# Hand-synchronised two-layer hypergraph convolution: PSUM bank assignment of the aggregation phases and pipeline lags of the middle phase reworked

A Trainium2 kernel in raw Bass, reviewed for correctness before it was run.

## The reference

~~~python
import numpy as np
import jax
import jax.numpy as jnp
def _softmax(x, axis=-1):
    return jax.nn.softmax(x, axis=axis)
def _gelu(x):
    return jax.nn.gelu(x, approximate=True)
def _silu(x):
    return jax.nn.silu(x)
def _sigmoid(x):
    return jax.nn.sigmoid(x)
def _layernorm(x, axis=-1, eps=1e-05):
    m = jnp.mean(x, axis=axis, keepdims=True)
    v = jnp.var(x, axis=axis, keepdims=True)
    return (x - m) / jnp.sqrt(v + eps)
def _scatter_add(tgt, idx, src, axis=0):
    return tgt.at[idx].add(src)
def _segment_sum(src, seg, n):
    return jax.ops.segment_sum(src, seg, n)
kernel_name = 'mk_adj_resnorm_d1_adj_r2_25e19c'
def setup_inputs(seed: int=0):
    np.random.seed(seed)
    _w = jnp.asarray
    def _rec_inputs():
        import jax
        import jax.numpy as jnp
        _gk = jax.random.key(seed)
        x = 7.22e-05 + 1 * jax.random.normal(jax.random.fold_in(_gk, 1), (8, 1024, 256), jnp.float32)
        _a = jax.random.bernoulli(jax.random.fold_in(_gk, 2), 0.015625, (8, 1024, 1024))
        _a = jnp.logical_or(_a, jnp.swapaxes(_a, -1, -2))
        _a = jnp.logical_or(_a, jnp.eye(1024, dtype=bool))
        _af = _a.astype(jnp.float32)
        _af = _af * jax.random.uniform(jax.random.fold_in(_gk, 3), (8, 1024, 1024), jnp.float32, 0.05, 1)
        adj = _af
        return (x, adj)
    x, adj = _rec_inputs()
    def _L0_gnn_setup():
        import jax, jax.numpy as jnp
        import numpy as np
        EPS_LN = 1e-05
        def hypergraph_conv(x, adj, W, b):
            N, C, _ = adj.shape
            H = (adj != 0).astype(x.dtype)
            w = adj.reshape(N, -1)[:, :C]
            xw = jnp.einsum('ncd,hd->nch', x, W)
            Dn = jnp.einsum('nce,ne->nc', H, w)
            Dn = jnp.where(Dn > 0, 1.0 / Dn, 0.0)
            Be = H.sum(axis=1)
            Be = jnp.where(Be > 0, 1.0 / Be, 0.0)
            m = Be[:, :, None] * jnp.einsum('nce,nch->neh', H, xw)
            out = Dn[:, :, None] * jnp.einsum('nce,neh->nch', H, m)
            return out + b
        def layer_norm(x, g, b):
            mu = jnp.mean(x, axis=-1, keepdims=True)
            var = jnp.var(x, axis=-1, keepdims=True)
            return (x - mu) * jax.lax.rsqrt(var + EPS_LN) * g + b
        key = jax.random.key(seed)
        ks = jax.random.split(key, 4)
        N, C, Din, Dh, Dout = (16, 512, 256, 512, 256)
        x = jax.random.normal(ks[0], (N, C, Din), dtype=jnp.float32)
        adj = jax.random.uniform(ks[1], (N, C, C), dtype=jnp.float32, minval=0.1, maxval=1.0)
        W1 = jax.random.normal(ks[2], (Dh, Din), dtype=jnp.float32) * (1.0 / np.sqrt(Din))
        b1 = jnp.zeros((Dh,), dtype=jnp.float32)
        gamma = jnp.ones((Dh,), dtype=jnp.float32)
        beta = jnp.zeros((Dh,), dtype=jnp.float32)
        W2 = jax.random.normal(ks[3], (Dout, Dh), dtype=jnp.float32) * (1.0 / np.sqrt(Dh))
        b2 = jnp.zeros((Dout,), dtype=jnp.float32)
        return {'x': x, 'adj': adj, 'W1': W1, 'b1': b1, 'gamma': gamma, 'beta': beta, 'W2': W2, 'b2': b2}
    _L0_gnn_all = _L0_gnn_setup()
    _L0_gnn_in = {k: v for k, v in _L0_gnn_all.items() if k in ('W1', 'b1', 'gamma', 'beta', 'W2', 'b2')}
    del _L0_gnn_all
    return {'x': x, 'adj': adj, 'L0_gnn_W1': _L0_gnn_in['W1'], 'L0_gnn_b1': _L0_gnn_in['b1'], 'L0_gnn_gamma': _L0_gnn_in['gamma'], 'L0_gnn_beta': _L0_gnn_in['beta'], 'L0_gnn_W2': _L0_gnn_in['W2'], 'L0_gnn_b2': _L0_gnn_in['b2']}
def reference(x, adj, L0_gnn_W1, L0_gnn_b1, L0_gnn_gamma, L0_gnn_beta, L0_gnn_W2, L0_gnn_b2):
    import jax
    import jax.numpy as jnp
    def _L0_gnn_ref(x, adj, W1, b1, gamma, beta, W2, b2):
        import jax, jax.numpy as jnp
        import numpy as np
        EPS_LN = 1e-05
        def hypergraph_conv(x, adj, W, b):
            N, C, _ = adj.shape
            H = (adj != 0).astype(x.dtype)
            w = adj.reshape(N, -1)[:, :C]
            xw = jnp.einsum('ncd,hd->nch', x, W)
            Dn = jnp.einsum('nce,ne->nc', H, w)
            Dn = jnp.where(Dn > 0, 1.0 / Dn, 0.0)
            Be = H.sum(axis=1)
            Be = jnp.where(Be > 0, 1.0 / Be, 0.0)
            m = Be[:, :, None] * jnp.einsum('nce,nch->neh', H, xw)
            out = Dn[:, :, None] * jnp.einsum('nce,neh->nch', H, m)
            return out + b
        def layer_norm(x, g, b):
            mu = jnp.mean(x, axis=-1, keepdims=True)
            var = jnp.var(x, axis=-1, keepdims=True)
            return (x - mu) * jax.lax.rsqrt(var + EPS_LN) * g + b
        h = jax.nn.relu(hypergraph_conv(x, adj, W1, b1))
        h = layer_norm(h, gamma, beta)
        y = hypergraph_conv(h, adj, W2, b2)
        return y + x
    x = _layernorm(x + _L0_gnn_ref(x, adj, L0_gnn_W1, L0_gnn_b1, L0_gnn_gamma, L0_gnn_beta, L0_gnn_W2, L0_gnn_b2), axis=-1)
    return x
_drawn_inputs = setup_inputs
def setup_inputs(seed=0):
    import zlib
    import numpy as np
    out = dict(_drawn_inputs(seed))
    spreads = {'L0_gnn_b1': (0.0, 0.1),
     'L0_gnn_gamma': (1.0, 0.2),
     'L0_gnn_beta': (0.0, 0.1),
     'L0_gnn_b2': (0.0, 0.1)}
    factors = {}
    for name, (base, spread) in spreads.items():
        noise = np.random.default_rng([zlib.crc32(name.encode()), seed]).standard_normal(out[name].shape)
        drawn = base * np.exp(spread * noise) if base else spread * noise
        out[name] = jnp.asarray(drawn.astype(out[name].dtype))
    for name, factor in factors.items():
        out[name] = (out[name] * factor).astype(out[name].dtype)
    return out
~~~

## The kernel before

This version passed the check below.

~~~python
from contextlib import ExitStack
import concourse.bass as bass
from concourse import mybir
P = 128
F32 = mybir.dt.float32
F32R = mybir.dt.float32r
BF16 = mybir.dt.bfloat16
ALU = mybir.AluOpType
ACT = mybir.ActivationFunctionType
EPS = 1e-5
SLOTS = 4
BANK = 512
T_LAG = 4
Q_LAG = 5
def graph_kernel(nc: bass.Bass, x, adj, w1t, b1, gamma, beta, w2t, b2, out):
    N, C, D = x.shape
    DH = w1t.shape[1]
    K = C // P
    DB = D // P
    HB = DH // P
    CH = C // BANK
    PAIRS = K // 2
    assert C == K * P and D * 2 == BANK and DH == BANK and K == 8 and SLOTS * 2 == K and N >= 3
    adj_rows = adj.rearrange("n (p k) e -> n p k e", k=K)
    x_rows = x.rearrange("n (p k) d -> n p k d", k=K)
    out_rows = out.rearrange("n (p k) d -> n p k d", k=K)
    with ExitStack() as ctx:
        def sb(name, shape, dt=F32):
            return ctx.enter_context(nc.sbuf_tensor(name, shape, dt))
        def sem(name):
            return ctx.enter_context(nc.semaphore(name))
        adj_sb = sb("adj_sb", [P, SLOTS, C])
        H = sb("H", [P, K, C], F32R)
        HT = sb("HT", [P, K, C], F32R)
        x_sb = sb("x_sb", [P, K, D])
        resid = sb("resid", [P, K, D])
        feat = sb("feat", [P, K, 2 * D], F32R)
        mid = sb("mid", [P, K, 2 * D], F32R)
        shared = nc.sbuf_base
        vT = sb("vT", [P, 2, DB, C], F32R)
        H16 = nc.alloc_sbuf_tensor_at("H16", [P, K, C], BF16, offset=shared)
        hid = sb("hid", [P, K, DH])
        hidT = sb("hidT", [P, 2, 2, HB, P], F32R)
        w1p = sb("w1p", [P, 2, DB, DH], F32R)
        w2p = sb("w2p", [P, HB, 2 * D], F32R)
        w_row = sb("w_row", [P, C])
        b1_row = sb("b1_row", [P, DH])
        b2_row = sb("b2_row", [P, D])
        bw_row = sb("bw_row", [P, D])
        ident = sb("ident", [P, P])
        ident16 = sb("ident16", [P, P], BF16)
        scaled_lo = sb("scaled_lo", [P, 2, D])
        add_lo = sb("add_lo", [P, 2, D])
        whole = sb("whole", [P, 2, D])
        gcol = sb("gcol", [P, HB])
        bcol = sb("bcol", [P, HB])
        half = sb("half", [P, K])
        count = sb("count", [P, K])
        count1 = sb("count1", [P, K])
        binv = sb("binv", [P, K])
        dsum = sb("dsum", [P, K])
        dsafe = sb("dsafe", [P, K])
        drec = sb("drec", [P, K])
        dinv = sb("dinv", [P, K])
        stats = sb("stats", [P, K, 6])
        mv = sb("mv", [P, K, 2])
        veps = sb("veps", [P, K])
        rstd = sb("rstd", [P, K])
        stats2 = sb("stats2", [P, K, 6])
        mv2 = sb("mv2", [P, K, 2])
        veps2 = sb("veps2", [P, K])
        rstd2 = sb("rstd2", [P, K])
        banks = [ctx.enter_context(nc.psum_tensor(f"bank{i}", [P, BANK], F32)) for i in range(8)]
        w1_raw = resid[:, 0:4, :].rearrange("p a d -> p (a d)").rearrange("p (b h) -> p b h", b=DB)
        w2_raw = resid[:, 4:8, :]
        beta_cols = hid[:, 0, :].rearrange("p (b m) -> p b m", b=HB)
        ssum = hid[:, 0:K // 2, :].rearrange("p a (b d) -> p (a b) d", d=D)
        prod_junk = hid[:, 6:8, :].rearrange("p a h -> p (a h)")
        adj_in = [sem(f"adj_in{i}") for i in range(SLOTS)]
        x_in, w_in, weights_in = sem("x_in"), sem("w_in"), sem("weights_in")
        y_out = [sem(f"y_out{i}") for i in range(PAIRS)]
        ident_zero, ident_set, half_set = sem("ident_zero"), sem("ident_set"), sem("half_set")
        w_hi, w_lo, w2_scaled, beta_set = sem("w_hi"), sem("w_lo"), sem("w2_scaled"), sem("beta_set")
        bw_done, bw_set = sem("bw_done"), sem("bw_set")
        h16_set, h_even, h_odd = sem("h16_set"), sem("h_even"), sem("h_odd")
        ht_done, ht_set = sem("ht_done"), sem("ht_set")
        x_hi, x_lo, resid_set = sem("x_hi"), sem("x_lo"), sem("resid_set")
        count_set, binv_set = sem("count_set"), sem("binv_set")
        dsum_set, dsafe_set, drec_set, dinv_set = sem("dsum_set"), sem("dsafe_set"), sem("drec_set"), sem("dinv_set")
        u_done, v_done, z_done, tT_done = sem("u_done"), sem("v_done"), sem("z_done"), sem("tT_done")
        q_done, p_done, s_done = sem("q_done"), sem("p_done"), sem("s_done")
        u_scaled, u_whole, u_hi, u_lo = sem("u_scaled"), sem("u_whole"), sem("u_hi"), sem("u_lo")
        p_scaled, p_whole, p_hi, p_lo = sem("p_scaled"), sem("p_whole"), sem("p_hi"), sem("p_lo")
        v_hi, v_lo = sem("v_hi"), sem("v_lo")
        z_set, relu_set, bn_set, mv_set = sem("z_set"), sem("relu_set"), sem("bn_set"), sem("mv_set")
        veps_set, rstd_set, t_set = sem("veps_set"), sem("rstd_set"), sem("t_set")
        tT_hi, tT_lo = sem("tT_hi"), sem("tT_lo")
        q_copied, q_beta, q_whole, q_hi, q_lo = (sem("q_copied"), sem("q_beta"), sem("q_whole"),
                                                 sem("q_hi"), sem("q_lo"))
        s_scaled, s_resid, s_set = sem("s_scaled"), sem("s_resid"), sem("s_set")
        bn2_set, mv2_set, veps2_set, rstd2_set, y_set = (sem("bn2_set"), sem("mv2_set"),
                                                         sem("veps2_set"), sem("rstd2_set"), sem("y_set"))
        EARLY = K - 2
        P_ORDER = ([(j, range(EARLY)) for j in range(4)] + [(j, range(EARLY, K)) for j in range(4)]
                   + [(j, range(K)) for j in range(4, K)])
        def over_graphs(eng, body):
            body(0, True, False)
            with eng.Fori(0, N - 2) as m:
                body(m + 1, False, False)
            body(N - 1, False, True)
        block = ctx.enter_context(nc.Block())
        @block.sync
        def _(sp):
            def load_adj(n, k):
                sp.dma_start(adj_sb[:, k % SLOTS, :], adj_rows[n, :, k, :]).then_inc(adj_in[k % SLOTS], 16)
            def store_result(n):
                for i in range(PAIRS):
                    sp.wait_ge(y_set, n * K + 2 * i + 2)
                    sp.dma_start(out_rows[n, :, 2 * i:2 * i + 2, :],
                                 ssum[:, 2 * i:2 * i + 2, :]).then_inc(y_out[i], 16)
            for k in range(SLOTS):
                load_adj(0, k)
            sp.dma_start(x_sb[:], x_rows[0]).then_inc(x_in, 16)
            for k in range(SLOTS, K):
                sp.wait_ge(h16_set, k - SLOTS + 1)
                load_adj(0, k)
            def graph(n, first, last):
                if not last:
                    for k in range(SLOTS):
                        sp.wait_ge(h16_set, n * K + K - SLOTS + k + 1)
                        load_adj(n + 1, k)
                    sp.wait_ge(dsum_set, (n + 1) * K)
                    sp.dma_start(w_row[:], adj[n + 1, 0, :].partition_broadcast(P)).then_inc(w_in, 16)
                if not first:
                    store_result(n - 1)
                if not last:
                    for k in range(SLOTS, K):
                        sp.wait_ge(h16_set, (n + 1) * K + k - SLOTS + 1)
                        load_adj(n + 1, k)
                        if k == SLOTS + 1:
                            sp.wait_ge(resid_set, 2 * (n + 1))
                            sp.dma_start(x_sb[:], x_rows[n + 1]).then_inc(x_in, 16)
                else:
                    store_result(n)
            over_graphs(sp, graph)
            for i in range(PAIRS):
                sp.wait_ge(y_out[i], 16 * N)
        @block.scalar
        def _(act):
            act.dma_start(w1_raw, w1t.rearrange("(b p) h -> p b h", p=P)).then_inc(weights_in, 16)
            act.dma_start(w2_raw, w2t.rearrange("(b p) d -> p b d", p=P)).then_inc(weights_in, 16)
            act.dma_start(w_row[:], adj[0, 0, :].partition_broadcast(P)).then_inc(w_in, 16)
            act.dma_start(b1_row[:], b1.partition_broadcast(P)).then_inc(weights_in, 16)
            act.dma_start(b2_row[:], b2.partition_broadcast(P)).then_inc(weights_in, 16)
            act.dma_start(gcol[:], gamma).then_inc(weights_in, 16)
            act.dma_start(bcol[:], beta).then_inc(weights_in, 16)
            def odd_h(n, k):
                act.wait_ge(h16_set, n * K + k + 1)
                nc.scalar.activation(H[:, k, :], H16[:, k, :], ACT.Copy).then_inc(h_odd, 1)
            def x_high(n, i):
                if i == 0:
                    act.wait_ge(x_in, 16 * (n + 1))
                nc.scalar.activation(feat[:, 2 * i:2 * i + 2, 0:D], x_sb[:, 2 * i:2 * i + 2, :],
                                     ACT.Copy).then_inc(x_hi, 1)
            for k in (1, 3):
                odd_h(0, k)
            for i in range(PAIRS):
                x_high(0, i)
            for k in (5, 7):
                odd_h(0, k)
            act.wait_ge(weights_in, 96)
            nc.scalar.activation(w1p[:, 0], w1_raw, ACT.Copy).then_inc(w_hi, 1)
            def graph(n, first, last):
                def store_ht(j):
                    act.wait_ge(ht_done, n * K + j + 1)
                    nc.scalar.activation(HT[:, j, :], banks[4 + j % 2][:, :].bitcast(BF16), ACT.Copy,
                                         accum_out=count[:, j:j + 1]).then_inc(ht_set, 1)
                if not first:
                    act.wait_ge(s_done, n * K)
                    act.wait_ge(binv_set, n * K)
                store_ht(0)
                store_ht(1)
                for j in range(K):
                    act.wait_ge(u_done, n * K + j + 1)
                    act.wait_ge(binv_set, n * K + j + 1)
                    if j >= 2:
                        act.wait_ge(u_whole, n * K + j - 1)
                    elif not first:
                        act.wait_ge(s_resid, n * K)
                    nc.scalar.activation(scaled_lo[:, j % 2, :], banks[6 + j % 2][:, D:2 * D], ACT.Copy,
                                         scale=binv[:, j:j + 1]).then_inc(u_scaled, 1)
                    act.wait_ge(u_whole, n * K + j + 1)
                    nc.scalar.activation(mid[:, j, 0:D], whole[:, j % 2, :], ACT.Copy).then_inc(u_hi, 1)
                    if j + 2 < K:
                        store_ht(j + 2)
                if first:
                    act.wait_ge(w2_scaled, HB)
                    nc.scalar.activation(w2p[:, :, 0:D], w2_raw, ACT.Copy).then_inc(w_hi, 1)
                for g in range(DB * CH):
                    h, b = g // DB, g % DB
                    act.wait_ge(v_done, n * DB * CH + g + 1)
                    nc.scalar.activation(vT[:, 0, b, h * BANK:(h + 1) * BANK], banks[g][:, :],
                                         ACT.Copy).then_inc(v_hi, 1)
                for step in range(K + Q_LAG + 1):
                    j = step - Q_LAG - 1
                    if 0 <= j:
                        act.wait_ge(q_done, n * K + j + 1)
                        if j >= 2:
                            act.wait_ge(q_beta, n * K + j - 1)
                        nc.scalar.activation(scaled_lo[:, j % 2, :], banks[2 + j % 2][:, D:2 * D],
                                             ACT.Copy).then_inc(q_copied, 1)
                    if step < K:
                        act.wait_ge(z_set, n * K + step + 1)
                        nc.scalar.activation(hid[:, step, :], hid[:, step, :], ACT.Relu).then_inc(relu_set, 1)
                    i = step - T_LAG
                    if 0 <= i < K:
                        act.wait_ge(tT_done, n * K + i + 1)
                        if i >= 2:
                            act.wait_ge(q_done, n * K + i - 1)
                        nc.scalar.activation(hidT[:, i % 2, 0].rearrange("p b m -> p (b m)"), banks[i % 2][:, :],
                                             ACT.Copy).then_inc(tT_hi, 1)
                    if 0 <= j:
                        act.wait_ge(q_whole, n * K + j + 1)
                        nc.scalar.activation(feat[:, j, 0:D], whole[:, j % 2, :], ACT.Copy).then_inc(q_hi, 1)
                for j in range(K):
                    act.wait_ge(p_done, n * K + j + 1)
                    if j < 2:
                        act.wait_ge(q_beta, n * K + K)
                    else:
                        act.wait_ge(p_whole, n * K + j - 1)
                    nc.scalar.activation(scaled_lo[:, j % 2, :], banks[4 + j % 4][:, D:2 * D], ACT.Copy,
                                         scale=binv[:, j:j + 1]).then_inc(p_scaled, 1)
                    act.wait_ge(p_whole, n * K + j + 1)
                    nc.scalar.activation(mid[:, j, 0:D], whole[:, j % 2, :], ACT.Copy).then_inc(p_hi, 1)
                if not last:
                    odd_h(n + 1, 1)
                    odd_h(n + 1, 3)
                    odd_h(n + 1, 5)
                for j in range(K):
                    act.wait_ge(s_done, n * K + j + 1)
                    if j < 2:
                        act.wait_ge(p_whole, n * K + K)
                    else:
                        act.wait_ge(s_resid, n * K + j - 1)
                    nc.scalar.activation(scaled_lo[:, j % 2, :], banks[j % 4][:, D:2 * D], ACT.Copy,
                                         scale=dinv[:, j:j + 1]).then_inc(s_scaled, 1)
                    if not last:
                        if j == 0:
                            odd_h(n + 1, 7)
                        elif j <= PAIRS:
                            x_high(n + 1, j - 1)
            over_graphs(act, graph)
        @block.gpsimd
        def _(pool):
            nc.gpsimd.memset(ident[:], 0.0).then_inc(ident_zero, 1)
            nc.gpsimd.memset(ident16[:], 0.0).then_inc(ident_zero, 1)
            nc.gpsimd.memset(half[:], -0.5).then_inc(half_set, 1)
            pool.wait_ge(ident_zero, 2)
            for m in (ident, ident16):
                nc.gpsimd.affine_select(out=m[:], in_=m[:], compare_op=ALU.not_equal, fill=1.0, base=0,
                                        pattern=[[-1, P]], channel_multiplier=1).then_inc(ident_set, 1)
            pool.wait_ge(half_set, 1)
            def output_power(n, group, size):
                lo = group % (K // size) * size if size < K else 0
                pool.wait_ge(veps2_set, n + 1 + (group if size < K else 0))
                nc.gpsimd.tensor_tensor(rstd2[:, lo:lo + size], veps2[:, lo:lo + size], half[:, 0:size],
                                        ALU.pow).then_inc(rstd2_set, 1)
            def graph(n, first, last):
                for j in range(K):
                    pool.wait_ge(u_hi, n * K + j + 1)
                    nc.gpsimd.tensor_tensor(mid[:, j, D:2 * D], whole[:, j % 2, :], mid[:, j, 0:D].bitcast(F32),
                                            ALU.subtract).then_inc(u_lo, 1)
                if not first:
                    output_power(n - 1, 0, K)
                for step in range(K + Q_LAG + 1):
                    j = step - Q_LAG - 1
                    if 0 <= j:
                        pool.wait_ge(q_copied, n * K + j + 1)
                        if j >= 2:
                            pool.wait_ge(q_whole, n * K + j - 1)
                        elif not first:
                            pool.wait_ge(s_set, n * K)
                        nc.gpsimd.tensor_tensor(add_lo[:, j % 2, :], scaled_lo[:, j % 2, :], bw_row[:],
                                                ALU.add).then_inc(q_beta, 1)
                    if 2 <= step <= K and step % 2 == 0:
                        i = step // 2 - 1
                        pool.wait_ge(veps_set, n * PAIRS + i + 1)
                        nc.gpsimd.tensor_tensor(rstd[:, 2 * i:2 * i + 2], veps[:, 2 * i:2 * i + 2], half[:, 0:2],
                                                ALU.pow).then_inc(rstd_set, 1)
                    if 0 <= j:
                        pool.wait_ge(q_hi, n * K + j + 1)
                        nc.gpsimd.tensor_tensor(feat[:, j, D:2 * D], whole[:, j % 2, :],
                                                feat[:, j, 0:D].bitcast(F32), ALU.subtract).then_inc(q_lo, 1)
                for j in range(K):
                    pool.wait_ge(p_hi, n * K + j + 1)
                    nc.gpsimd.tensor_tensor(mid[:, j, D:2 * D], whole[:, j % 2, :], mid[:, j, 0:D].bitcast(F32),
                                            ALU.subtract).then_inc(p_lo, 1)
                pool.wait_ge(resid_set, 2 * (n + 1))
                for j in range(K):
                    pool.wait_ge(s_scaled, n * K + j + 1)
                    if j < 2:
                        pool.wait_ge(q_whole, n * K + K)
                    else:
                        pool.wait_ge(s_set, n * K + j - 1)
                    nc.gpsimd.tensor_tensor(add_lo[:, j % 2, :], scaled_lo[:, j % 2, :], resid[:, j, :],
                                            ALU.add).then_inc(s_resid, 1)
                    if last and j % 2 and j > 1:
                        output_power(n, j // 2 - 1, 2)
                if last:
                    output_power(n, PAIRS - 1, 2)
            over_graphs(pool, graph)
        @block.vector
        def _(dve):
            def set_h16(n, k):
                dve.wait_ge(adj_in[k % SLOTS], 16 * (2 * n + k // SLOTS + 1))
                nc.vector.tensor_scalar(H16[:, k, :], adj_sb[:, k % SLOTS, :], 0.0, None,
                                        ALU.not_equal).then_inc(h16_set, 1)
            def even_h(n, k):
                dve.wait_ge(h16_set, n * K + k + 1)
                nc.vector.tensor_copy(H[:, k, :], H16[:, k, :]).then_inc(h_even, 1)
            def x_low(n, i):
                dve.wait_ge(x_hi, n * PAIRS + i + 1)
                nc.vector.tensor_tensor(feat[:, 2 * i:2 * i + 2, D:2 * D], x_sb[:, 2 * i:2 * i + 2, :],
                                        feat[:, 2 * i:2 * i + 2, 0:D].bitcast(F32), ALU.subtract).then_inc(x_lo, 1)
            for k in range(SLOTS):
                set_h16(0, k)
                if k % 2 == 0:
                    even_h(0, k)
            for i in range(PAIRS):
                x_low(0, i)
            for k in range(SLOTS, K):
                set_h16(0, k)
                if k % 2 == 0:
                    even_h(0, k)
            dve.wait_ge(weights_in, 96)
            for b in range(HB):
                nc.vector.tensor_copy(beta_cols[:, b, :], bcol[:, b:b + 1].to_broadcast([P, P])).then_inc(beta_set, 1)
            dve.wait_ge(w_hi, 1)
            nc.vector.tensor_tensor(w1p[:, 1], w1_raw, w1p[:, 0].bitcast(F32), ALU.subtract).then_inc(w_lo, 1)
            def output_stats(n, j):
                dve.wait_ge(s_set, n * K + j + 1)
                nc.vector.bn_stats(stats2[:, j, :], ssum[:, j, :]).then_inc(bn2_set, 1)
            def output_aggregate(j):
                nc.vector.bn_aggr(mv2[:, j, :], stats2[:, j, :]).then_inc(mv2_set, 1)
            def output_epsilon(n, lo, size):
                dve.wait_ge(mv2_set, n * K + lo + size)
                nc.vector.tensor_scalar(veps2[:, lo:lo + size], mv2[:, lo:lo + size, 1], EPS, None,
                                        ALU.add).then_inc(veps2_set, 1)
            def output_pair(n, i, powers):
                dve.wait_ge(rstd2_set, powers)
                for j in (2 * i, 2 * i + 1):
                    nc.vector.tensor_scalar(ssum[:, j, :], ssum[:, j, :], mv2[:, j, 0:1], rstd2[:, j:j + 1],
                                            ALU.subtract, ALU.mult).then_inc(y_set, 1)
            def graph(n, first, last):
                def combine(j, scaled, done, bank):
                    dve.wait_ge(scaled, n * K + j + 1)
                    nc.vector.scalar_tensor_tensor(whole[:, j % 2, :], bank[:, 0:D], binv[:, j:j + 1],
                                                   scaled_lo[:, j % 2, :], ALU.mult, ALU.add).then_inc(done, 1)
                def row_sum(k):
                    if k > 0:
                        dve.wait_ge(dsum_set, n * K + k)
                    (dve.wait_ge(h_odd, n * PAIRS + k // 2 + 1) if k % 2
                     else dve.wait_ge(h_even, n * PAIRS + k // 2 + 1))
                    nc.vector.tensor_tensor_reduce(out=prod_junk, in0=H[:, k, :].bitcast(F32), in1=w_row[:],
                                                   scale=1.0, scalar=0.0, op0=ALU.mult, op1=ALU.add,
                                                   accum_out=dsum[:, k:k + 1]).then_inc(dsum_set, 1)
                if not first:
                    dve.wait_ge(tT_done, n * K)
                    dve.wait_ge(p_lo, n * K)
                dve.wait_ge(w_in, 16 * (n + 1))
                for j in range(K):
                    dve.wait_ge(ht_set, n * K + j + 1)
                    nc.vector.tensor_scalar(count1[:, j:j + 1], count[:, j:j + 1], 1.0, None,
                                            ALU.max).then_inc(count_set, 1)
                    dve.wait_ge(count_set, n * K + j + 1)
                    nc.vector.reciprocal(binv[:, j:j + 1], count1[:, j:j + 1]).then_inc(binv_set, 1)
                    if j < K - 2:
                        row_sum(j)
                    if j >= 2:
                        dve.wait_ge(u_lo, n * K + j - 1)
                    combine(j, u_scaled, u_whole, banks[6 + j % 2])
                def v_low(g):
                    h, b = g // DB, g % DB
                    dve.wait_ge(v_hi, n * DB * CH + g + 1)
                    nc.vector.tensor_tensor(vT[:, 1, b, h * BANK:(h + 1) * BANK], banks[g][:, :],
                                            vT[:, 0, b, h * BANK:(h + 1) * BANK].bitcast(F32),
                                            ALU.subtract).then_inc(v_lo, 1)
                if first:
                    dve.wait_ge(bw_done, 1)
                    nc.vector.tensor_copy(bw_row[:], banks[0][:, 0:D]).then_inc(bw_set, 1)
                    for b in range(HB):
                        nc.vector.tensor_scalar(w2_raw[:, b, :], w2_raw[:, b, :], gcol[:, b:b + 1], None,
                                                ALU.mult).then_inc(w2_scaled, 1)
                    dve.wait_ge(w2_scaled, HB)
                    dve.wait_ge(w_hi, 2)
                    nc.vector.tensor_tensor(w2p[:, :, D:2 * D], w2_raw, w2p[:, :, 0:D].bitcast(F32),
                                            ALU.subtract).then_inc(w_lo, 1)
                if not first:
                    for j in range(K):
                        if j > 0:
                            dve.wait_ge(bn2_set, (n - 1) * K + j)
                        output_stats(n - 1, j)
                        if j > 0:
                            output_aggregate(j - 1)
                    dve.wait_ge(bn2_set, n * K)
                row_sum(K - 2)
                if not first:
                    output_aggregate(K - 1)
                    output_epsilon(n - 1, 0, K)
                v_low(0)
                row_sum(K - 1)
                dve.wait_ge(dsum_set, (n + 1) * K)
                nc.vector.scalar_tensor_tensor(dsafe[:], dsum[:], 0.0, dsum[:], ALU.is_le,
                                               ALU.max).then_inc(dsafe_set, 1)
                dve.wait_ge(dsafe_set, n + 1)
                nc.vector.reciprocal(drec[:], dsafe[:]).then_inc(drec_set, 1)
                dve.wait_ge(drec_set, n + 1)
                nc.vector.scalar_tensor_tensor(dinv[:], dsum[:], 0.0, drec[:], ALU.is_gt,
                                               ALU.mult).then_inc(dinv_set, 1)
                if not first:
                    output_pair(n - 1, 0, n)
                v_low(1)
                if not first:
                    output_pair(n - 1, 1, n)
                    output_pair(n - 1, 2, n)
                v_low(2)
                if not first:
                    output_pair(n - 1, 3, n)
                v_low(3)
                dve.wait_ge(dinv_set, n + 1)
                def t_low(j):
                    dve.wait_ge(tT_hi, n * K + j + 1)
                    nc.vector.tensor_tensor(hidT[:, j % 2, 1].rearrange("p b m -> p (b m)"), banks[j % 2][:, :],
                                            hidT[:, j % 2, 0].rearrange("p b m -> p (b m)").bitcast(F32),
                                            ALU.subtract).then_inc(tT_lo, 1)
                for step in range(K + Q_LAG + 1):
                    if 0 < step <= K:
                        dve.wait_ge(relu_set, n * K + step)
                        nc.vector.bn_stats(stats[:, step - 1, :], hid[:, step - 1, :]).then_inc(bn_set, 1)
                        dve.wait_ge(bn_set, n * K + step)
                    if step < K:
                        if step < PAIRS and not first:
                            dve.wait_ge(y_out[step], 16 * n)
                        dve.wait_ge(z_done, n * K + step + 1)
                        nc.vector.scalar_tensor_tensor(hid[:, step, :], banks[4 + step % 4][:, :],
                                                       dinv[:, step:step + 1], b1_row[:],
                                                       ALU.mult, ALU.add).then_inc(z_set, 1)
                    elif step < K + T_LAG:
                        t_low(step - T_LAG)
                    if 0 < step <= K:
                        j = step - 1
                        nc.vector.bn_aggr(mv[:, j, :], stats[:, j, :]).then_inc(mv_set, 1)
                        if j % 2:
                            dve.wait_ge(mv_set, n * K + j + 1)
                            nc.vector.tensor_scalar(veps[:, j - 1:j + 1], mv[:, j - 1:j + 1, 1], EPS, None,
                                                    ALU.add).then_inc(veps_set, 1)
                    j = step - Q_LAG - 1
                    if 0 <= j:
                        dve.wait_ge(q_beta, n * K + j + 1)
                        if j < 2:
                            dve.wait_ge(u_lo, n * K + K)
                        else:
                            dve.wait_ge(q_lo, n * K + j - 1)
                        nc.vector.tensor_tensor(whole[:, j % 2, :], banks[2 + j % 2][:, 0:D], add_lo[:, j % 2, :],
                                                ALU.add).then_inc(q_whole, 1)
                    if T_LAG <= step < K:
                        t_low(step - T_LAG)
                    j = step - T_LAG + 1
                    if 0 <= j < K:
                        dve.wait_ge(rstd_set, n * PAIRS + j // 2 + 1)
                        nc.vector.tensor_scalar(hid[:, j, :], hid[:, j, :], mv[:, j, 0:1], rstd[:, j:j + 1],
                                                ALU.subtract, ALU.mult).then_inc(t_set, 1)
                def residual(i):
                    b = slice(i * K // 2, (i + 1) * K // 2)
                    nc.vector.scalar_tensor_tensor(resid[:, b, :], x_sb[:, b, :], 2.0,
                                                   b2_row[:].unsqueeze(1).to_broadcast([P, K // 2, D]),
                                                   ALU.mult, ALU.add).then_inc(resid_set, 1)
                if not first:
                    dve.wait_ge(s_resid, n * K)
                residual(0)
                if not last:
                    dve.wait_ge(z_done, n * K + K)
                    set_h16(n + 1, 0)
                dve.wait_ge(q_lo, n * K + K)
                for j in range(K):
                    if j >= 2:
                        dve.wait_ge(p_lo, n * K + j - 1)
                    combine(j, p_scaled, p_whole, banks[4 + j % 4])
                    if j == 0:
                        residual(1)
                    if not last and j + 1 < K:
                        set_h16(n + 1, j + 1)
                if not last:
                    dve.wait_ge(p_done, n * K + K)
                    even_h(n + 1, 0)
                    even_h(n + 1, 2)
                    even_h(n + 1, 4)
                for j in range(K):
                    if last and j > 0:
                        dve.wait_ge(bn2_set, n * K + j)
                    dve.wait_ge(s_resid, n * K + j + 1)
                    nc.vector.scalar_tensor_tensor(ssum[:, j, :], banks[j % 4][:, 0:D], dinv[:, j:j + 1],
                                                   add_lo[:, j % 2, :], ALU.mult, ALU.add).then_inc(s_set, 1)
                    if not last:
                        if j == 0:
                            even_h(n + 1, 6)
                        elif 2 <= j < 2 + PAIRS:
                            x_low(n + 1, j - 2)
                    else:
                        if j > 0:
                            output_aggregate(j - 1)
                        if j > 0 and j % 2 == 0:
                            output_epsilon(n, j - 2, 2)
                        output_stats(n, j)
                        if j >= 4 and j % 2 == 0:
                            output_pair(n, j // 2 - 2, N - 1 + j // 2 - 1)
                if last:
                    output_pair(n, PAIRS - 2, N - 1 + PAIRS - 1)
                    dve.wait_ge(bn2_set, n * K + K)
                    output_aggregate(K - 1)
                    output_epsilon(n, K - 2, 2)
                    output_pair(n, PAIRS - 1, N - 1 + PAIRS)
            over_graphs(dve, graph)
        @block.tensor
        def _(pe):
            pe.wait_ge(ident_set, 2)
            def graph(n, first, last):
                def transpose_h(j):
                    if j >= 2:
                        pe.wait_ge(ht_set, n * K + j - 1)
                    elif j == 0 and not first:
                        pe.wait_ge(p_whole, n * K)
                    for k in range(K):
                        if j == 0:
                            pe.wait_ge(h16_set, n * K + k + 1)
                        mm = nc.tensor.transpose(banks[4 + j % 2][:, :].bitcast(BF16)[:, k * P:(k + 1) * P],
                                                 H16[:, k, j * P:(j + 1) * P], ident16[:])
                    mm.then_inc(ht_done, 1)
                transpose_h(0)
                transpose_h(1)
                pe.wait_ge(x_lo, PAIRS * (n + 1))
                pe.wait_ge(h_even, PAIRS * (n + 1))
                pe.wait_ge(h_odd, PAIRS * (n + 1))
                for j in range(K):
                    if j >= 2:
                        pe.wait_ge(u_whole, n * K + j - 1)
                    for k in range(K):
                        mm = nc.tensor.matmul(banks[6 + j % 2][:, :], H[:, k, j * P:(j + 1) * P], feat[:, k, :],
                                              start=(k == 0), stop=(k == K - 1))
                    mm.then_inc(u_done, 1)
                    if j + 2 < K:
                        transpose_h(j + 2)
                if first:
                    pe.wait_ge(beta_set, HB)
                    pe.wait_ge(weights_in, 96)
                    for b in range(HB):
                        mm = nc.tensor.matmul(banks[0][:, 0:D], beta_cols[:, b, :], w2_raw[:, b, :],
                                              start=(b == 0), stop=(b == HB - 1))
                    mm.then_inc(bw_done, 1)
                if not first:
                    pe.wait_ge(s_set, n * K)
                else:
                    pe.wait_ge(bw_set, 1)
                for g in range(DB * CH):
                    h, b = g // DB, g % DB
                    for k in range(K):
                        for part in range(2):
                            if g == 0:
                                pe.wait_ge((u_hi, u_lo)[part], n * K + k + 1)
                                pe.wait_ge(ht_set, n * K + k + 1)
                            mm = nc.tensor.matmul(banks[g][:, :], mid[:, k, part * D + b * P:part * D + (b + 1) * P],
                                                  HT[:, k, h * BANK:(h + 1) * BANK],
                                                  start=(k == 0 and part == 0), stop=(k == K - 1 and part == 1))
                    mm.then_inc(v_done, 1)
                if first:
                    pe.wait_ge(w_lo, 2)
                for step in range(K + Q_LAG):
                    j = step
                    if j < K:
                        if j % 4 == 0:
                            pe.wait_ge(v_lo, n * DB * CH + (j // 4 + 1) * DB)
                        if j >= 4:
                            pe.wait_ge(z_set, n * K + j - 3)
                        for b in range(DB):
                            for part in range(2):
                                for wpart in range(2):
                                    mm = nc.tensor.matmul(banks[4 + j % 4][:, :], vT[:, part, b, j * P:(j + 1) * P],
                                                          w1p[:, wpart, b, :], start=(b + part + wpart == 0),
                                                          stop=(b + part + wpart == DB + 1))
                        mm.then_inc(z_done, 1)
                    j = step - T_LAG
                    if 0 <= j < K:
                        pe.wait_ge(t_set, n * K + j + 1)
                        if j >= 2:
                            pe.wait_ge(tT_lo, n * K + j - 1)
                        for b in range(HB):
                            mm = nc.tensor.transpose(banks[j % 2][:, b * P:(b + 1) * P],
                                                     hid[:, j, b * P:(b + 1) * P], ident[:])
                        mm.then_inc(tT_done, 1)
                    j = step - Q_LAG
                    if 0 <= j:
                        pe.wait_ge(tT_lo, n * K + j + 1)
                        if j >= 2:
                            pe.wait_ge(q_whole, n * K + j - 1)
                        for b in range(HB):
                            for part in range(2):
                                mm = nc.tensor.matmul(banks[2 + j % 2][:, :], hidT[:, j % 2, part, b, :],
                                                      w2p[:, b, :], start=(b + part == 0), stop=(b + part == HB))
                        mm.then_inc(q_done, 1)
                for j, blocks in P_ORDER:
                    for k in blocks:
                        if j < 2:
                            pe.wait_ge(q_lo, n * K + k + 1)
                        if k == 0 and j >= 4:
                            pe.wait_ge(p_whole, n * K + j - 3)
                        mm = nc.tensor.matmul(banks[4 + j % 4][:, :], H[:, k, j * P:(j + 1) * P],
                                              feat[:, k, :], start=(k == 0), stop=(k == K - 1))
                        if k == K - 1:
                            mm.then_inc(p_done, 1)
                for j, blocks in P_ORDER:
                    for k in blocks:
                        if j < 2:
                            pe.wait_ge(p_lo, n * K + k + 1)
                        if k == 0 and j >= 4:
                            pe.wait_ge(s_set, n * K + j - 3)
                        mm = nc.tensor.matmul(banks[j % 4][:, :], HT[:, k, j * P:(j + 1) * P],
                                              mid[:, k, :], start=(k == 0), stop=(k == K - 1))
                        if k == K - 1:
                            mm.then_inc(s_done, 1)
            over_graphs(pe, graph)
def kernel(**inputs):
    import numpy as np
    import concourse.bacc as bacc
    from concourse.bass_utils import run_bass_kernel_spmd
    laid_out = {
        "x": inputs["x"], "adj": inputs["adj"],
        "w1t": np.asarray(inputs["L0_gnn_W1"]).T, "b1": inputs["L0_gnn_b1"],
        "gamma": np.asarray(inputs["L0_gnn_gamma"]).reshape(-1, P).T,
        "beta": np.asarray(inputs["L0_gnn_beta"]).reshape(-1, P).T,
        "w2t": np.asarray(inputs["L0_gnn_W2"]).T, "b2": inputs["L0_gnn_b2"],
    }
    nc = bacc.Bacc("TRN2", target_bir_lowering=False, num_devices=1)
    arrays, args = {}, []
    for name, value in laid_out.items():
        a = np.ascontiguousarray(value)
        arrays[f"in_{name}"] = a
        args.append(nc.dram_tensor(f"in_{name}", a.shape, mybir.dt.from_np(a.dtype), kind="ExternalInput").ap())
    shape = arrays["in_x"].shape
    args.append(nc.dram_tensor("out_0", shape, F32, kind="ExternalOutput").ap())
    graph_kernel(nc, *args)
    result = run_bass_kernel_spmd(nc, [arrays], core_ids=[0])
    return result.results[0]["out_0"]
~~~

## The change

The change spreads the second layer's two aggregation phases over all eight PSUM banks instead of four each. The first uses banks 4 to 7 and then 0 to 3, and the second uses bank `j` for output block `j`, so most waits for a bank to drain can go. It also lengthens the transpose and projection lags by one step. The VectorE order inside each step is rearranged so that a layer-norm statistic is no longer consumed right after it is issued. The guards at the head of the next graph become per-bank waits on `s_set`.

~~~diff
--- before.py
+++ after.py
@@ -9,10 +9,10 @@
 ACT = mybir.ActivationFunctionType
 EPS = 1e-5
 SLOTS = 4
 BANK = 512
-T_LAG = 4
-Q_LAG = 5
+T_LAG = 5
+Q_LAG = 6
 def graph_kernel(nc: bass.Bass, x, adj, w1t, b1, gamma, beta, w2t, b2, out):
     N, C, D = x.shape
     DH = w1t.shape[1]
     K = C // P
@@ -227,9 +227,9 @@
                     if j < 2:
                         act.wait_ge(q_beta, n * K + K)
                     else:
                         act.wait_ge(p_whole, n * K + j - 1)
-                    nc.scalar.activation(scaled_lo[:, j % 2, :], banks[4 + j % 4][:, D:2 * D], ACT.Copy,
+                    nc.scalar.activation(scaled_lo[:, j % 2, :], banks[(4 + j) % 8][:, D:2 * D], ACT.Copy,
                                          scale=binv[:, j:j + 1]).then_inc(p_scaled, 1)
                     act.wait_ge(p_whole, n * K + j + 1)
                     nc.scalar.activation(mid[:, j, 0:D], whole[:, j % 2, :], ACT.Copy).then_inc(p_hi, 1)
                 if not last:
@@ -241,9 +241,9 @@
                     if j < 2:
                         act.wait_ge(p_whole, n * K + K)
                     else:
                         act.wait_ge(s_resid, n * K + j - 1)
-                    nc.scalar.activation(scaled_lo[:, j % 2, :], banks[j % 4][:, D:2 * D], ACT.Copy,
+                    nc.scalar.activation(scaled_lo[:, j % 2, :], banks[j][:, D:2 * D], ACT.Copy,
                                          scale=dinv[:, j:j + 1]).then_inc(s_scaled, 1)
                     if not last:
                         if j == 0:
                             odd_h(n + 1, 7)
@@ -281,10 +281,10 @@
                         elif not first:
                             pool.wait_ge(s_set, n * K)
                         nc.gpsimd.tensor_tensor(add_lo[:, j % 2, :], scaled_lo[:, j % 2, :], bw_row[:],
                                                 ALU.add).then_inc(q_beta, 1)
-                    if 2 <= step <= K and step % 2 == 0:
-                        i = step // 2 - 1
+                    if 3 <= step <= K + 1 and step % 2:
+                        i = (step - 3) // 2
                         pool.wait_ge(veps_set, n * PAIRS + i + 1)
                         nc.gpsimd.tensor_tensor(rstd[:, 2 * i:2 * i + 2], veps[:, 2 * i:2 * i + 2], half[:, 0:2],
                                                 ALU.pow).then_inc(rstd_set, 1)
                     if 0 <= j:
@@ -433,12 +433,15 @@
                     nc.vector.tensor_tensor(hidT[:, j % 2, 1].rearrange("p b m -> p (b m)"), banks[j % 2][:, :],
                                             hidT[:, j % 2, 0].rearrange("p b m -> p (b m)").bitcast(F32),
                                             ALU.subtract).then_inc(tT_lo, 1)
                 for step in range(K + Q_LAG + 1):
-                    if 0 < step <= K:
-                        dve.wait_ge(relu_set, n * K + step)
-                        nc.vector.bn_stats(stats[:, step - 1, :], hid[:, step - 1, :]).then_inc(bn_set, 1)
-                        dve.wait_ge(bn_set, n * K + step)
+                    j = step - T_LAG + 1
+                    if 0 <= j < K:
+                        dve.wait_ge(rstd_set, n * PAIRS + j // 2 + 1)
+                        nc.vector.tensor_scalar(hid[:, j, :], hid[:, j, :], mv[:, j, 0:1], rstd[:, j:j + 1],
+                                                ALU.subtract, ALU.mult).then_inc(t_set, 1)
+                    if 1 < step <= K + 1:
+                        dve.wait_ge(bn_set, n * K + step - 1)
                     if step < K:
                         if step < PAIRS and not first:
                             dve.wait_ge(y_out[step], 16 * n)
                         dve.wait_ge(z_done, n * K + step + 1)
@@ -446,15 +449,18 @@
                                                        dinv[:, step:step + 1], b1_row[:],
                                                        ALU.mult, ALU.add).then_inc(z_set, 1)
                     elif step < K + T_LAG:
                         t_low(step - T_LAG)
-                    if 0 < step <= K:
-                        j = step - 1
+                    if 1 < step <= K + 1:
+                        j = step - 2
                         nc.vector.bn_aggr(mv[:, j, :], stats[:, j, :]).then_inc(mv_set, 1)
                         if j % 2:
                             dve.wait_ge(mv_set, n * K + j + 1)
                             nc.vector.tensor_scalar(veps[:, j - 1:j + 1], mv[:, j - 1:j + 1, 1], EPS, None,
                                                     ALU.add).then_inc(veps_set, 1)
+                    if 0 < step <= K:
+                        dve.wait_ge(relu_set, n * K + step)
+                        nc.vector.bn_stats(stats[:, step - 1, :], hid[:, step - 1, :]).then_inc(bn_set, 1)
                     j = step - Q_LAG - 1
                     if 0 <= j:
                         dve.wait_ge(q_beta, n * K + j + 1)
                         if j < 2:
@@ -464,13 +470,8 @@
                         nc.vector.tensor_tensor(whole[:, j % 2, :], banks[2 + j % 2][:, 0:D], add_lo[:, j % 2, :],
                                                 ALU.add).then_inc(q_whole, 1)
                     if T_LAG <= step < K:
                         t_low(step - T_LAG)
-                    j = step - T_LAG + 1
-                    if 0 <= j < K:
-                        dve.wait_ge(rstd_set, n * PAIRS + j // 2 + 1)
-                        nc.vector.tensor_scalar(hid[:, j, :], hid[:, j, :], mv[:, j, 0:1], rstd[:, j:j + 1],
-                                                ALU.subtract, ALU.mult).then_inc(t_set, 1)
                 def residual(i):
                     b = slice(i * K // 2, (i + 1) * K // 2)
                     nc.vector.scalar_tensor_tensor(resid[:, b, :], x_sb[:, b, :], 2.0,
                                                    b2_row[:].unsqueeze(1).to_broadcast([P, K // 2, D]),
@@ -484,9 +485,9 @@
                 dve.wait_ge(q_lo, n * K + K)
                 for j in range(K):
                     if j >= 2:
                         dve.wait_ge(p_lo, n * K + j - 1)
-                    combine(j, p_scaled, p_whole, banks[4 + j % 4])
+                    combine(j, p_scaled, p_whole, banks[(4 + j) % 8])
                     if j == 0:
                         residual(1)
                     if not last and j + 1 < K:
                         set_h16(n + 1, j + 1)
@@ -498,9 +499,9 @@
                 for j in range(K):
                     if last and j > 0:
                         dve.wait_ge(bn2_set, n * K + j)
                     dve.wait_ge(s_resid, n * K + j + 1)
-                    nc.vector.scalar_tensor_tensor(ssum[:, j, :], banks[j % 4][:, 0:D], dinv[:, j:j + 1],
+                    nc.vector.scalar_tensor_tensor(ssum[:, j, :], banks[j][:, 0:D], dinv[:, j:j + 1],
                                                    add_lo[:, j % 2, :], ALU.mult, ALU.add).then_inc(s_set, 1)
                     if not last:
                         if j == 0:
                             even_h(n + 1, 6)
@@ -527,10 +528,10 @@
             def graph(n, first, last):
                 def transpose_h(j):
                     if j >= 2:
                         pe.wait_ge(ht_set, n * K + j - 1)
-                    elif j == 0 and not first:
-                        pe.wait_ge(p_whole, n * K)
+                    elif not first:
+                        pe.wait_ge(s_set, (n - 1) * K + 5 + j)
                     for k in range(K):
                         if j == 0:
                             pe.wait_ge(h16_set, n * K + k + 1)
                         mm = nc.tensor.transpose(banks[4 + j % 2][:, :].bitcast(BF16)[:, k * P:(k + 1) * P],
@@ -543,8 +544,10 @@
                 pe.wait_ge(h_odd, PAIRS * (n + 1))
                 for j in range(K):
                     if j >= 2:
                         pe.wait_ge(u_whole, n * K + j - 1)
+                    elif not first:
+                        pe.wait_ge(s_set, (n - 1) * K + 7 + j)
                     for k in range(K):
                         mm = nc.tensor.matmul(banks[6 + j % 2][:, :], H[:, k, j * P:(j + 1) * P], feat[:, k, :],
                                               start=(k == 0), stop=(k == K - 1))
                     mm.then_inc(u_done, 1)
@@ -556,11 +559,9 @@
                     for b in range(HB):
                         mm = nc.tensor.matmul(banks[0][:, 0:D], beta_cols[:, b, :], w2_raw[:, b, :],
                                               start=(b == 0), stop=(b == HB - 1))
                     mm.then_inc(bw_done, 1)
-                if not first:
-                    pe.wait_ge(s_set, n * K)
-                else:
+                if first:
                     pe.wait_ge(bw_set, 1)
                 for g in range(DB * CH):
                     h, b = g // DB, g % DB
                     for k in range(K):
@@ -610,21 +611,19 @@
                 for j, blocks in P_ORDER:
                     for k in blocks:
                         if j < 2:
                             pe.wait_ge(q_lo, n * K + k + 1)
-                        if k == 0 and j >= 4:
-                            pe.wait_ge(p_whole, n * K + j - 3)
-                        mm = nc.tensor.matmul(banks[4 + j % 4][:, :], H[:, k, j * P:(j + 1) * P],
+                        mm = nc.tensor.matmul(banks[(4 + j) % 8][:, :], H[:, k, j * P:(j + 1) * P],
                                               feat[:, k, :], start=(k == 0), stop=(k == K - 1))
                         if k == K - 1:
                             mm.then_inc(p_done, 1)
                 for j, blocks in P_ORDER:
                     for k in blocks:
                         if j < 2:
                             pe.wait_ge(p_lo, n * K + k + 1)
-                        if k == 0 and j >= 4:
-                            pe.wait_ge(s_set, n * K + j - 3)
-                        mm = nc.tensor.matmul(banks[j % 4][:, :], HT[:, k, j * P:(j + 1) * P],
+                        if k == 0 and j in (2, 3):
+                            pe.wait_ge(p_whole, n * K + 5 + j)
+                        mm = nc.tensor.matmul(banks[j][:, :], HT[:, k, j * P:(j + 1) * P],
                                               mid[:, k, :], start=(k == 0), stop=(k == K - 1))
                         if k == K - 1:
                             mm.then_inc(s_done, 1)
             over_graphs(pe, graph)
~~~

## The check

The check is the build for the chip, then a run in the instruction-level simulator with its race detector on. The run must end, and the outputs must be finite and agree with the reference within bounds. The ways it can end:

A. it passes
B. a data race: two accesses to the same memory (SBUF, PSUM or DRAM) that nothing orders, a PSUM bank conflict among them
C. a semaphore race: a wait that different increments can meet, or an increment or clear that is not ordered with a wait and can change what the wait sees
D. deadlock or hang: instructions wait on each other for ever, whether the build finds the cycle, the simulator stops, or the run times out
E. NaN or inf turns up in an output or on the way
F. wrong values: finite, but they differ from the reference by more than the check allows
G. a read of memory that was never written or still holds another tile's data, or an access out of bounds
H. the build refuses the kernel: no space, an operand or instruction that the hardware rules do not allow, or a check of the builder such as low-precision accumulation
I. the chip stops the program with an error

## The review, before the run

Below, P is the `p_done` phase and S is the `s_done` phase. K = 8, EARLY = 6, and counts are relative to `n * K`.

**P into banks 4..7, then 0..3.**
- Blocks 0 to 3 overwrite banks that held z 4 to 7. PE has waited for `t_set` 8 before the last transpose, and VectorE issues that after `z_set` 8. Safe.
- Blocks 4 and 5 take banks 0 and 1, last used by the hid transposes. PE waits for `tT_lo` 8 before Q 7, and `tT_lo` follows the ScalarE read. Safe.
- Blocks 6 and 7 take banks 2 and 3, last used by Q 6 and Q 7. The `range(EARLY, K)` blocks wait for `q_lo` 8, which follows `q_whole` 8. Safe.

**S into banks 0..7.** Banks 0 to 3 now hold P 4 to 7, so S block `j` below 4 needs `p_whole` at 5+j before its first matmul.
- j = 2 and 3: `pe.wait_ge(p_whole, n * K + 5 + j)` gives 7 and 8. Correct.
- j = 1 needs 6. S 0 has already run k = 0..5 and waited for `p_lo` 6. `p_lo` follows `p_hi`, which follows `p_whole`. Safe.
- j = 4 to 7 need P 0 to 3 drained. The k = 6, 7 blocks of S 0 have waited for `p_lo` 8. Safe.
- j = 0 needs 5. Its first matmul has k = 0 and `start=True`. The only wait in front of it is `pe.wait_ge(p_lo, n * K + k + 1)`, which is `p_lo` 1. That shows P 0 was consumed and says nothing of P 4. The waits for `p_lo` 2 to 6 come only after bank 0 has been written.

No other path supplies the order. PE no longer waits on `p_whole` in the P phase, because the old `k == 0 and j >= 4` guard is gone. `p_lo` 1 reaches back only through `p_hi` 1 and `p_whole` 1. `combine(4, ...)` waits for `p_scaled` 5 and `p_lo` 3, and neither holds PE back.

So two reads of bank 0 are unordered against S 0's first write. One is ScalarE's copy of `banks[(4 + j) % 8][:, D:2 * D]` at j = 4. The other is VectorE's combine of `banks[0][:, 0:D]`. In the old version P used banks 4 to 7 and S used 0 to 3, so `p_lo` 1 was enough there.

Timing gives some slack: 24 matmuls of P 5 to 7 lie between. VectorE, however, has `residual(1)` and several `set_h16` calls before combine 4, and `set_h16(n + 1, 4)` also waits on a DMA. Slack is not an order. The Trainium skill's PSUM page says that a TensorE write meeting another engine's access in the same bank and quadrant is an error.

**Head of the next graph.**
- `pe.wait_ge(s_set, (n - 1) * K + 5 + j)` protects banks 4 and 5.
- The `7 + j` waits protect banks 6 and 7. The second equals `n * K`, so it replaces the removed wait before the v matmuls. Safe.

**Lags (T_LAG 5, Q_LAG 6).**
- `veps` pair i is issued at VectorE step 2i+3. Pool takes it at steps 3, 5, 7, 9, and `t_set(2i)` uses it at step 2i+4.
- Transpose `j` runs at PE step j+5, after `t_set(j)` at VectorE step j+4.
- `t_low(j)` runs at step j+5 and Q `j` at PE step j+6. `q_whole(j)` runs at step j+7.
- Pool at step 7 does `q_beta(0)` before `rstd` 2. `q_beta(0)` needs only Q 0, whose inputs were ready at VectorE step 5. No cycle.
- Each of the eight blocks still increments once per semaphore per graph.
- `bn_aggr(j)` waits for `bn_set` j+1. The `hidT`, `scaled_lo`, `add_lo` and `whole` slots keep their guards.

**Numerics, shapes, space.** The arithmetic, dtypes and allocations are unchanged, and `(4 + j) % 8` agrees across PE, ScalarE and VectorE.

The place that deserves the least trust is the S loop's guard `if k == 0 and j in (2, 3)`, which leaves out j = 0.

Chances: A 8%, B 85%, C 1%, D 2%, E 0.5%, F 2%, G 0.5%, H 0.5%, I 0.5%.

Forecast: B.

## The result

The version failed with a data race.

~~~text
PsumBankConflict: PSUM bank conflict (core 0): Activation READ(bank0) and the earlier PE WRITE(bank0) both use PSUM bank 0, partitions 0-31, and nothing orders them: the earlier instruction is PE instruction #423 and engine Activation is only synchronized with PE instructions through #396. Two engines may not access one 2048-byte PSUM bank within the same 32-partition quadrant at the same time, reads included and whether or not their bytes overlap (here partitions 0-127 on PE and 0-127 on Activation): the bank is one single-ported RAM per partition and the hardware does not arbitrate. On trn2 the NEFF runs to completion and NRT reports TRAINIUM_NC_ERROR_TYPE_PSUM_COLLISION (NRT_EXEC_COMPLETED_WITH_ERR, code 1004), a colliding read can return corrupted data and a colliding Activation or DVE write is mostly dropped; measured for every pairing of a PE write, an Activation read or write and a DVE read or write in one block, clean across quadrants and across banks. Order the two with a semaphore wait, or put them on different banks. (neuron-cc's scheduler fences such pairs, in a pass concourse does not run; Tile serializes the accesses to each PSUM bank.)
Prior Instruction I-3007 :  PE Matmult wait:S[p_lo]>=3 out=[dt.float32@bank0_set:[[512, 128], [1, 512]]] in=[dt.float32r@mid_set+1024:[[4096, 128], [1, 512]], dt.float32r@HT_set+2048:[[8192, 128], [1, 128]]] start_tensor_calc=False stop_tensor_calc=False tile_size=(128, 128) tile_position=(0, 0) 
Current Instruction I-423 : ACT Activation wait:S[p_whole]>=3 out=[dt.float32@scaled_lo_set:[[512, 128], [1, 256]]] in=[dt.float32@bank0_set+256:[[512, 128], [1, 256]], 0, dt.float32@binv_set+4:[[8, 128], [1, 1]], 0] func=ActivationFunctionType.Copy  update:S[p_scaled]++1
~~~

## The repair

A later version passed the same check. Against the failing version:

~~~diff
--- before.py
+++ after.py
@@ -620,7 +620,7 @@
                     for k in blocks:
                         if j < 2:
                             pe.wait_ge(p_lo, n * K + k + 1)
-                        if k == 0 and j in (2, 3):
+                        if k == 0 and j < 4:
                             pe.wait_ge(p_whole, n * K + 5 + j)
                         mm = nc.tensor.matmul(banks[j][:, :], HT[:, k, j * P:(j + 1) * P],
                                               mid[:, k, :], start=(k == 0), stop=(k == K - 1))
~~~

## Why

**The fault.** The change lets the P phase write `banks[(4 + j) % 8]`, so P blocks 4 to 7 sit in banks 0 to 3. The S phase then writes `banks[j]`, so S block 0 overwrites the bank that holds P block 4. S 0 may start only after P 4 has been read by ScalarE (the `p_scaled` copy) and by VectorE (`combine`). That is `p_whole` at `n * K + 5`.

The new guard is `if k == 0 and j in (2, 3):`, which leaves out j = 0. At S 0, k = 0, the only wait is `pe.wait_ge(p_lo, n * K + k + 1)`, which is `p_lo` 1 in graph 0. It proves that P 0 was consumed. The P loop's old `p_whole` guard is gone as well, though it reached only `p_whole` 4 and would not have covered P 4 either. Nothing earlier in PE's stream covers P 4.

**How the message follows.**
- The PE matmul reads `mid_set+1024` and `HT_set+2048`. With rows of 512 and 1024 elements that is k = 2, with column offset 0, so j = 0. Its wait `p_lo` 3 is `n * K + 3` with n = 0. This is S 0, k = 2, in graph 0.
- The ScalarE instruction uses `binv_set+4` and `bank0_set+256`, and waits for `p_whole` 3, which is `n * K + j - 1` with n = 0 and j = 4. This is the copy of P 4.
- ScalarE waited for `p_done` 5, raised by the last matmul of P 4. After it PE issues 24 matmuls for P 5 to 7 and three for S 0. That makes 27, which equals 423 − 396.

`p_lo` 3 needs only `p_hi` 3. ScalarE, in its own order, must still copy P 3, wait for `p_whole` 4 and raise `p_hi` 4 before it copies P 4. PE could therefore reach k = 2 first. The message calls the PE write the earlier one. On that reading the k = 0 matmul with `start=True` had already replaced P 4's sum.

**The repair.** `if k == 0 and j < 4:` adds `p_whole` 5 before S 0 and `p_whole` 6 before S 1. `combine(4, ...)` raises `p_whole` 5 only after its own read of bank 0, and it first waits for `p_scaled` 5, which ends ScalarE's read. Both reads are then finished before S 0's first write, so this is a cure and not a silenced check.

It adds no cycle: combine 4 waits for `p_scaled` 5 and `p_lo` 3, and the `set_h16` calls before it in VectorE's order wait for adjacency loads; none of these depends on this graph's S phase. The version with this one line changed passed.

The j = 1 part adds no order. S 0's k = 5 has already waited for `p_lo` 6, which follows `p_whole` 6. A guard on j = 0, 2 and 3 alone should also be enough (not run).

The lag constants, the Pool and VectorE reordering, and the `s_set` waits at the head of the next graph have nothing to do with the fault. They stand unchanged in the passing version.

**Not settled.** The run stopped at the first conflict. It does not show whether VectorE's read of bank 0 would also have been reported, nor what output values the failing version would have given.

## On a chip

It can do harm on a chip. The Trainium skill's PSUM page reports that a TensorE write overlapping a ScalarE or VectorE read in one bank and quadrant raises `PSUM_COLLISION`, ends with status 1004 and mostly gives the reader wrong data. By the code, even without overlap, PE arriving first replaces P 4's sum with S 0's partial sum before it is read; how often either would happen was not run.

## The review in hindsight

The review was right, and it named the conflict the tool reported. The deciding step was to compute the `p_whole` value each S block needs (j = 0: 5, j = 1: 6, j = 2: 7, j = 3: 8) and then look for a wait in PE's stream that implies it. For j = 0 it found only `p_lo` 1 and followed it back: "`p_lo` 1 reaches back only through `p_hi` 1 and `p_whole` 1."

It separated j = 1 correctly as covered by `p_lo` 6, which agrees with that part of the repair being redundant.

It noted "Timing gives some slack: 24 matmuls of P 5 to 7 lie between" and did not accept that as an order. The message shows PE past all 24 and at S 0's third matmul. No real flaw is visible.

## What to carry to other kernels

When two phases that used disjoint PSUM banks are made to share them, list for each bank its last accesses by the other engines and its next first writer, and work out the semaphore value that the writer needs. Then check that a wait reached before that very first write implies the value: waits on later k steps come after the bank has been overwritten. When a guard covers only some block indices, check each omitted index separately, since here j = 1 was covered by earlier waits and j = 0 was not.
